# Reordering of the per-batch schedule in the first attention pass across the scalar, vector and tensor engines, with the routing work of earlier batches spread differently between the score blocks

A Trainium2 kernel in raw Bass, reviewed for correctness before it was run.

## The reference

~~~python
import numpy as np
import jax
import jax.numpy as jnp
def _softmax(x, axis=-1):
    return jax.nn.softmax(x, axis=axis)
def _gelu(x):
    return jax.nn.gelu(x, approximate=True)
def _silu(x):
    return jax.nn.silu(x)
def _sigmoid(x):
    return jax.nn.sigmoid(x)
def _layernorm(x, axis=-1, eps=1e-05):
    m = jnp.mean(x, axis=axis, keepdims=True)
    v = jnp.var(x, axis=axis, keepdims=True)
    return (x - m) / jnp.sqrt(v + eps)
def _scatter_add(tgt, idx, src, axis=0):
    return tgt.at[idx].add(src)
def _segment_sum(src, seg, n):
    return jax.ops.segment_sum(src, seg, n)
kernel_name = 'mk_hybrid_d1_jaxref_r8_e7793c'
def setup_inputs(seed: int=0):
    np.random.seed(seed)
    _w = jnp.asarray
    def _L0_attn_a_setup():
        import jax, jax.numpy as jnp
        import numpy as np
        D_MODEL = 128
        D_QK = 128
        NUM_HEADS = 16
        HEAD_DIM = D_QK // NUM_HEADS
        V_DIM = D_MODEL // NUM_HEADS
        B, S = (2, 256)
        key = jax.random.key(seed)
        ks = jax.random.split(key, 9)
        sc = 0.02
        return {'x': jax.random.normal(ks[0], (B, S, D_MODEL), dtype=jnp.float32), 'Wqk': jax.random.normal(ks[1], (D_MODEL, 2 * D_QK), dtype=jnp.float32) * sc, 'bqk': jax.random.normal(ks[2], (2 * D_QK,), dtype=jnp.float32) * sc, 'Wv': jax.random.normal(ks[3], (D_MODEL, D_MODEL), dtype=jnp.float32) * sc, 'bv': jax.random.normal(ks[4], (D_MODEL,), dtype=jnp.float32) * sc, 'Wn': jax.random.normal(ks[5], (D_MODEL, NUM_HEADS), dtype=jnp.float32) * sc, 'bn': jax.random.normal(ks[6], (NUM_HEADS,), dtype=jnp.float32) * sc, 'Wo': jax.random.normal(ks[7], (D_MODEL, D_MODEL), dtype=jnp.float32) * sc, 'bo': jax.random.normal(ks[8], (D_MODEL,), dtype=jnp.float32) * sc}
    _L0_attn_a_in = _L0_attn_a_setup()
    def _L0_attn_b_setup():
        import jax, jax.numpy as jnp
        import numpy as np
        D_MODEL = 128
        N_HEADS = 16
        key = jax.random.key(seed)
        ks = jax.random.split(key, 9)
        B, L, D = (4, 256, D_MODEL)
        s = 1.0 / np.sqrt(D)
        return {'x': jax.random.normal(ks[0], (B, L, D), dtype=jnp.float32), 'wq': jax.random.normal(ks[1], (D, D), dtype=jnp.float32) * s, 'bq': jnp.zeros((D,), dtype=jnp.float32), 'wk': jax.random.normal(ks[2], (D, D), dtype=jnp.float32) * s, 'bk': jnp.zeros((D,), dtype=jnp.float32), 'wv': jax.random.normal(ks[3], (D, D), dtype=jnp.float32) * s, 'bv': jnp.zeros((D,), dtype=jnp.float32), 'wo': jax.random.normal(ks[4], (D, D), dtype=jnp.float32) * s, 'bo': jnp.zeros((D,), dtype=jnp.float32)}
    _L0_attn_b_in = _L0_attn_b_setup()
    def _L0_ffn_setup():
        import math
        import jax, jax.numpy as jnp
        from jax import lax
        import numpy as np
        E = 16
        K = 2
        CF = 1.25
        key = jax.random.key(seed)
        k0, k1, k2, k3, k4 = jax.random.split(key, 5)
        B, S, D, H = (2, 256, 128, 128)
        scale = 0.02
        return {'x': jax.random.normal(k0, (B, S, D), dtype=jnp.float32), 'router_w': jax.random.normal(k1, (D, E), dtype=jnp.float32) * scale, 'gate_w': jax.random.normal(k2, (E, D, H), dtype=jnp.float32) * scale, 'up_w': jax.random.normal(k3, (E, D, H), dtype=jnp.float32) * scale, 'down_w': jax.random.normal(k4, (E, H, D), dtype=jnp.float32) * scale}
    _L0_ffn_in = _L0_ffn_setup()
    _d = {'L0_attn_a_x': _L0_attn_a_in['x'], 'L0_attn_a_Wqk': _L0_attn_a_in['Wqk'], 'L0_attn_a_bqk': _L0_attn_a_in['bqk'], 'L0_attn_a_Wv': _L0_attn_a_in['Wv'], 'L0_attn_a_bv': _L0_attn_a_in['bv'], 'L0_attn_a_Wn': _L0_attn_a_in['Wn'], 'L0_attn_a_bn': _L0_attn_a_in['bn'], 'L0_attn_a_Wo': _L0_attn_a_in['Wo'], 'L0_attn_a_bo': _L0_attn_a_in['bo'], 'L0_attn_b_wq': _L0_attn_b_in['wq'], 'L0_attn_b_bq': _L0_attn_b_in['bq'], 'L0_attn_b_wk': _L0_attn_b_in['wk'], 'L0_attn_b_bk': _L0_attn_b_in['bk'], 'L0_attn_b_wv': _L0_attn_b_in['wv'], 'L0_attn_b_bv': _L0_attn_b_in['bv'], 'L0_attn_b_wo': _L0_attn_b_in['wo'], 'L0_attn_b_bo': _L0_attn_b_in['bo'], 'L0_ffn_router_w': _L0_ffn_in['router_w'], 'L0_ffn_gate_w': _L0_ffn_in['gate_w'], 'L0_ffn_up_w': _L0_ffn_in['up_w'], 'L0_ffn_down_w': _L0_ffn_in['down_w']}
    _x0 = _d['L0_attn_a_x']
    _d['L0_attn_a_x'] = jax.random.normal(jax.random.fold_in(jax.random.key(seed), 1), (16, 512, 128), dtype=_x0.dtype)
    del _x0
    return _d
def reference(L0_attn_a_x, L0_attn_a_Wqk, L0_attn_a_bqk, L0_attn_a_Wv, L0_attn_a_bv, L0_attn_a_Wn, L0_attn_a_bn, L0_attn_a_Wo, L0_attn_a_bo, L0_attn_b_wq, L0_attn_b_bq, L0_attn_b_wk, L0_attn_b_bk, L0_attn_b_wv, L0_attn_b_bv, L0_attn_b_wo, L0_attn_b_bo, L0_ffn_router_w, L0_ffn_gate_w, L0_ffn_up_w, L0_ffn_down_w):
    def _L0_attn_a_ref(x, Wqk, bqk, Wv, bv, Wn, bn, Wo, bo):
        import jax, jax.numpy as jnp
        import numpy as np
        D_MODEL = 128
        D_QK = 128
        NUM_HEADS = 16
        HEAD_DIM = D_QK // NUM_HEADS
        V_DIM = D_MODEL // NUM_HEADS
        B, S = (2, 256)
        b, s, _ = x.shape
        qk = x @ Wqk + bqk
        v = x @ Wv + bv
        n = x @ Wn + bn
        qk = qk.reshape(b, s, 2, NUM_HEADS, HEAD_DIM)
        q, k = (qk[:, :, 0], qk[:, :, 1])
        v = v.reshape(b, s, NUM_HEADS, V_DIM)
        scores = jnp.einsum('bthd,bshd->bhts', q, k)
        mask = jnp.tril(jnp.ones((s, s), dtype=scores.dtype))
        n_exp = jnp.exp(jnp.transpose(n, (0, 2, 1)))
        attn = scores * mask / n_exp[:, :, :, None]
        ctx = jnp.einsum('bhts,bshd->bthd', attn, v)
        ctx = ctx.reshape(b, s, D_MODEL)
        return ctx @ Wo + bo
    def _L0_attn_b_ref(x, wq, bq, wk, bk, wv, bv, wo, bo):
        import jax, jax.numpy as jnp
        import numpy as np
        D_MODEL = 128
        N_HEADS = 16
        B, L, D = x.shape
        H = N_HEADS
        d_k = D // H
        scale = 1.0 / np.sqrt(d_k).astype(np.float32)
        def proj(w, b):
            return (x @ w.T + b).reshape(B, L, H, d_k).transpose(0, 2, 1, 3)
        Q = proj(wq, bq)
        K = proj(wk, bk)
        V = proj(wv, bv)
        scores = jnp.einsum('bhqd,bhkd->bhqk', Q, K) * scale
        u = min(L, max(1, int(np.log(L))))
        top_u = jax.lax.top_k(scores.max(axis=-1), u)[1]
        q_sel = jnp.take_along_axis(Q, top_u[..., None], axis=2)
        attn = jax.nn.softmax(jnp.einsum('bhud,bhkd->bhuk', q_sel, K) * scale, axis=-1)
        ctx = jnp.einsum('bhuk,bhkd->bhud', attn, V)
        bi = jnp.arange(B)[:, None, None]
        hi = jnp.arange(H)[None, :, None]
        padded = jnp.zeros((B, H, L, d_k), dtype=x.dtype).at[bi, hi, top_u].set(ctx)
        out = padded.transpose(0, 2, 1, 3).reshape(B, L, D)
        return out @ wo.T + bo
    def _L0_ffn_ref(x, router_w, gate_w, up_w, down_w):
        import math
        import jax, jax.numpy as jnp
        from jax import lax
        import numpy as np
        E = 16
        K = 2
        CF = 1.25
        B, S, D = x.shape
        xf = x.reshape(-1, D)
        T = B * S
        capacity = max(1, math.ceil(T * K / E * CF))
        Cbuf = K * capacity
        logits = xf @ router_w
        probs = jax.nn.softmax(logits, axis=-1)
        w, idx = lax.top_k(probs, K)
        oh = jax.nn.one_hot(idx, E, dtype=w.dtype)
        rank = jnp.cumsum(oh, axis=0) - oh
        myrank = jnp.sum(rank * oh, axis=-1)
        keep = myrank < capacity
        w = jnp.where(keep, w, 0.0)
        flat_e = idx.reshape(-1)
        flat_w = w.reshape(-1)
        keep_f = keep.reshape(-1)
        tok = jnp.repeat(jnp.arange(T, dtype=jnp.int32), K)
        ohk = jax.nn.one_hot(flat_e, E, dtype=jnp.int32) * keep_f[:, None].astype(jnp.int32)
        pos = jnp.cumsum(ohk, axis=0) - ohk
        slot = jnp.sum(pos * ohk, axis=-1)
        e_idx = jnp.where(keep_f, flat_e, E)
        dispatch = jnp.full((E + 1, Cbuf), T, dtype=jnp.int32).at[e_idx, slot].set(tok)
        wbuf = jnp.zeros((E + 1, Cbuf), dtype=w.dtype).at[e_idx, slot].set(flat_w)
        dispatch = dispatch[:E]
        wbuf = wbuf[:E]
        x_pad = jnp.concatenate([xf, jnp.zeros((1, D), xf.dtype)], axis=0)
        xe = x_pad[dispatch]
        gate = jnp.einsum('ecd,edh->ech', xe, gate_w)
        up = jnp.einsum('ecd,edh->ech', xe, up_w)
        hidden = jax.nn.silu(gate) * up
        out = jnp.einsum('ech,ehd->ecd', hidden, down_w)
        out = out * wbuf[:, :, None]
        combined = jnp.zeros((T + 1, D), dtype=xf.dtype).at[dispatch.reshape(-1)].add(out.reshape(-1, D))
        return combined[:T].reshape(B, S, D)
    x = L0_attn_a_x
    x = x + _L0_attn_a_ref(_layernorm(x, axis=-1), L0_attn_a_Wqk, L0_attn_a_bqk, L0_attn_a_Wv, L0_attn_a_bv, L0_attn_a_Wn, L0_attn_a_bn, L0_attn_a_Wo, L0_attn_a_bo)
    x = x + _L0_ffn_ref(_layernorm(x, axis=-1), L0_ffn_router_w, L0_ffn_gate_w, L0_ffn_up_w, L0_ffn_down_w)
    x = x + _L0_attn_b_ref(_layernorm(x, axis=-1), L0_attn_b_wq, L0_attn_b_bq, L0_attn_b_wk, L0_attn_b_bk, L0_attn_b_wv, L0_attn_b_bv, L0_attn_b_wo, L0_attn_b_bo)
    x = x + _L0_ffn_ref(_layernorm(x, axis=-1), L0_ffn_router_w, L0_ffn_gate_w, L0_ffn_up_w, L0_ffn_down_w)
    return x
_drawn_inputs = setup_inputs
def setup_inputs(seed=0):
    import zlib
    import numpy as np
    out = dict(_drawn_inputs(seed))
    spreads = {'L0_attn_b_bq': (0.0, 0.609),
     'L0_attn_b_bk': (0.0, 0.601),
     'L0_attn_b_bv': (0.0, 0.743),
     'L0_attn_b_bo': (0.0, 0.1)}
    factors = {'L0_attn_a_bn': 8.0,
     'L0_attn_a_bo': 2.681,
     'L0_ffn_router_w': 8.0,
     'L0_ffn_gate_w': 8.0,
     'L0_ffn_up_w': 8.0,
     'L0_ffn_down_w': 8.0}
    for name, (base, spread) in spreads.items():
        noise = np.random.default_rng([zlib.crc32(name.encode()), seed]).standard_normal(out[name].shape)
        drawn = base * np.exp(spread * noise) if base else spread * noise
        out[name] = jnp.asarray(drawn.astype(out[name].dtype))
    for name, factor in factors.items():
        out[name] = (out[name] * factor).astype(out[name].dtype)
    return out
~~~

## The kernel before

This version passed the check below.

Parts that the change does not touch are left out, as marked.

~~~python
from contextlib import ExitStack
import concourse.bass as bass
from concourse import mybir
F32 = mybir.dt.float32
BF16 = mybir.dt.bfloat16
I32 = mybir.dt.int32
U32 = mybir.dt.uint32
ALU = mybir.AluOpType
ACT = mybir.ActivationFunctionType
AX = mybir.AxisListType
P = 128
D = 128
H = 16
DH = D // H
GH = 4
NG = H // GH
E = 16
K = 2
B = 16
SEQ = 512
TB = SEQ // P
T = B * SEQ
NT = T // P
CAP = -(-T * K * 5 // (E * 4))
UT = 2
UR = UT * P
SPAN = K * CAP + UR
GU = 2
GT = GU * UT
NX = 4
FIRST = (0, 0, B // 2)
LAST = (B, B // 2, B)
UNITS = tuple(-(-((b1 - b0) * SEQ * K // UR + E - 1) // (GU * NX)) * GU * NX for b0, b1 in zip(FIRST, LAST))
GRP = tuple(n // GU for n in UNITS)
GBASE = (0, GRP[0], GRP[0] + GRP[1])
TABLE = max(UNITS)
DUMMY = E * SPAN
UNSENT = DUMMY + UR
ZROW = tuple(n * UR for n in UNITS)
SEND2 = 3 * B // 2
MID = B // 2
TOPU = 6
QG = P // NG
UA = TB * NG
RING = 3
PAIRS = TB * H // 2
HALF = SEQ // 2
LOWEST = -3.0e38
SLOTU = 8
EPS = 1e-5
SCALE = float(DH) ** -0.5
CALLS = B + 3
LNMAX = -(-K * CAP // UR)
def build(nc, w, out):
    ctx = ExitStack()
    with ctx:
        def sb(name, shape, dt=F32):
            return ctx.enter_context(nc.sbuf_tensor(name, shape, dt))
        def pb(name):
            return ctx.enter_context(nc.psum_tensor(name, [P, 512], F32))
        def sem(name):
            return ctx.enter_context(nc.semaphore(name))
        dispA = nc.dram_tensor("dispA", [DUMMY + UR, D], F32).ap()
        dispB = nc.dram_tensor("dispB", [DUMMY + UR, D], F32).ap()
        disp = (dispA, dispA, dispB)
        ybuf0 = nc.dram_tensor("ybuf0", [ZROW[0] + P, D], F32).ap()
        ybufA = nc.dram_tensor("ybufA", [ZROW[1] + P, D], F32).ap()
        ybufB = nc.dram_tensor("ybufB", [ZROW[2] + P, D], F32).ap()
# ... lines 69 to 195 left out
        VSTEP = D + DH
# ... lines 197 to 212 left out
        pair = [ctx.enter_context(nc.psum_tensor(f"pair{i}", [P, 2, 512], F32)) for i in range(RING)]
# ... lines 214 to 231 left out
        WLOADS = 20
        def settle(eng):
            eng.sem_inc(s["settled"], 1)
        AHEAD = 16
# ... lines 236 to 265 left out
        BLANK = 16 * (5 + E)
        ZEROED = (16 * (5 + E), 16 * (5 + 3 * E), 16 * (5 + 3 * E))
# ... lines 268 to 272 left out
        def _(sp):
# ... lines 274 to 316 left out
            def experts(seg):
# ... lines 318 to 325 left out
                for h in range(2):
                    sp.wait_ge(s[f"sent{h}"], 16 * TB * K * (LAST[seg] + (B if seg else 0)) // 2)
                if seg == 1:
                    sp.wait_ge(s["bsc_done"], 2 * PAIRS * (B - 1))
# ... lines 330 to 361 left out
        def _(pool):
# ... lines 363 to 418 left out
            def fetch(g, h):
                pool.wait_ge(s["slg_ready"], g + 1)
                settle(pool)
                for j in range(TB * K):
                    pool.indirect_dma_start(
                        out=yg[h][:, j, :], out_offset=None, in_=ybuf[0 if g < B else 1 if g < SEND2 else 2],
                        in_offset=bass.IndirectOffsetOnAxis(ap=slg[h][:, j:j + 1], axis=0),
                    ).then_inc(s[f"got{h}"], 16)
# ... lines 427 to 445 left out
            def masked_v(b, h, c, first=False):
                pool.wait_ge(s["tok_ready"], 2 * b + 2)
                if not first:
                    pool.wait_ge(s["pv_done"], (b - 1) * UA + GH * (c + 1))
                dst = vm[:, c, :].rearrange("p (j x) -> p j x", x=VSTEP)[:, :, 0:D].rearrange(
                    "p j (g y) -> p j g y", y=GH * DH)[:, :, :, 0:DH]
                src = toks[h][:, c, D:2 * D].rearrange("p (g j d) -> p j g d", g=NG, j=GH)
                pool.tensor_copy(dst, src).then_inc(s["vm_ready"], 1)
            def attention_a(b, u, h, last=True, next=True, fetch=True, before=True):
# ... lines 455 to 481 left out
            def key_differences(n, k):
                pool.wait_ge(s["bkT_ready"], n + 1)
                pool.tensor_tensor(kTs[k][:, SEQ:], kTs[k][:, 0:HALF], kTs[k][:, HALF:SEQ], ALU.subtract).then_inc(s["kdiff_done"], 1)
            def normed(b, n, dst, kind, q, call):
                pool.wait_ge(s["rstd_ready"], call + 1)
                at = slice(q * TB, q * TB + TB)
                pool.tensor_tensor(dst[:, :, :], xs[:, tiles_of(b), :], rstd[:, at].unsqueeze(2).to_broadcast([P, TB, D]),
# ... lines 489 to 492 left out
            def body(b, u, h, x, last=True, next=True, fetch_=True, before=True):
                if not next:
                    for g in range(NX):
                        copies(1, g)
# ... lines 497 to 508 left out
                if last:
                    normed(b - 1, b - 1 + B, xnf[1 - h], "ffn", 0, b + 2 + CALLS)
                if fetch_:
                    normed(b + 2, b + 2 + B, xnb[(x + 2) % 4], "att", int(last), b + 2 + CALLS)
# ... lines 513 to 516 left out
            for g in range(GRP[1]):
# ... lines 518 to 523 left out
                if g == 10:
                    normed(B - 1, 2 * B - 1, xnf[1], "ffn", 0, B + 2 + CALLS)
                if g == 15:
                    send(2 * B - 1, B - 1, 1)
# ... lines 528 to 537 left out
        def _(act):
# ... lines 539 to 542 left out
            act.wait_ge(s["wnr"], 2)
            def turned(n, kind, dst, src=bank[0]):
                act.wait_ge(s[kind + "_tp_done"], n + 1)
                act.activation(dst[:, :], src[:, :], ACT.Copy).then_inc(s[kind + "_xT_ready"], 1)
            def apply_norm(b, n, dst, kind, q, call):
                act.wait_ge(s["rstd_ready"], call + 1)
                if kind == "ffn":
                    act.wait_ge(s["xnf_free"], n + 1)
                for j in range(TB):
                    at = q * TB + j
                    last = act.activation(dst[:, j, :], xs[:, b * TB + j, :], ACT.Identity, bias=nmr[:, at:at + 1],
                                          scale=rstd[:, at:at + 1])
                last.then_inc(s[kind + "_xn_ready"], 1)
            def route_exp(g):
                act.wait_ge(s["lsub_done"], g + 1)
                act.activation(lexp[:, :, :], lsub[:, :, :], ACT.Exp).then_inc(s["lexp_done"], 1)
            act.wait_ge(s["consts3"], 1)
            def log_scale(b):
                act.wait_ge(s["n_done"], b + 1)
                act.activation(einv[:, :], bank[3][:, :], ACT.Exp, bias=cols[:, 2:3], scale=-1.0).then_inc(s["einv_ready"], 1)
            def keys_turns(b, h):
                act.wait_ge(s["k_done"], b + 1)
                act.activation(kTs[h][:, 0:SEQ], bank[3][:, :], ACT.Identity, bias=cols[:, 1:2]).then_inc(s["kT_ready"], 1)
                act.wait_ge(s["qT_ready"], b + 1)
                for j in range(GH):
                    last = act.activation(apart[h][:, j, :], qTs[h][:, :], ACT.Copy, scale=inturn[:, j:j + 1])
                last.then_inc(s["turns_ready"], 1)
            def context_a(b):
                act.wait_ge(s["pv_done"], b * UA + UA)
                act.activation(ctxT[:, :], bank[1][:, :], ACT.Copy).then_inc(s["ctxT_ready"], 1)
            def attention_a(b, u, h, last=True, next=True, fetch=True, before=True):
                if before:
                    route_exp(b - 2)
                if last:
                    context_a(b - 1)
                if next:
                    turned(b + 1, "att", xnT, bank[3])
                    log_scale(b + 1)
                if last:
                    apply_norm(b - 1, b - 1, xnf[1 - h], "ffn", 0, b + 2)
                if next:
                    keys_turns(b + 1, 1 - h)
                if fetch:
                    apply_norm(b + 2, b + 2, xna, "att", int(last), b + 2)
                if last:
                    turned(b - 1, "ffn", xfT)
            apply_norm(0, 0, xna, "att", 0, 0)
            turned(0, "att", xnT, bank[3])
            log_scale(0)
            keys_turns(0, 0)
            apply_norm(1, 1, xna, "att", 0, 1)
            each_batch_b(act, attention_a)
            route_exp(B - 2)
            context_a(B - 1)
            apply_norm(B - 1, B - 1, xnf[1], "ffn", 0, B + 2)
            turned(B - 1, "ffn", xfT)
            route_exp(B - 1)
            def experts(seg, pieces=None):
                base, G = GBASE[seg], GRP[seg]
                def xT(g):
                    act.wait_ge(s["xe_tp"], g + 1 + base)
                    act.activation(xeT[g % 2][:, :, :].rearrange("p j d -> p (j d)"), (bank[2] if seg else bank[0])[:, :],
                                   ACT.Copy).then_inc(s["xeT_ready"], 1)
                def silu(g):
                    act.wait_ge(s["gu_done"], g + 1 + base)
                    act.activation(sg[g % 2][:, :, :].rearrange("p j n -> p (j n)"), bank[3 + 2 * (g % 2)][:, :],
                                   ACT.Silu).then_inc(s["silu_done"], 1)
                def copies(g, ex):
                    act.wait_ge(s["y_done"], base + g - NX + 1)
                    for u in range(GU):
                        last = act.activation(unit_w[g % NX][:, u, :], f_w[:, bass.ds(ex[u], 1), :].rearrange("p a n -> p (a n)"),
                                              ACT.Copy)
                    last.then_inc(s["unit_w_act"], 1)
                if seg == 0:
                    clear_tails(act, seg, range(E // 2, E))
                xT(0)
                ex = ()
                for g in range(G):
                    if g + 1 < G:
                        xT(g + 1)
                    silu(g)
                    if seg == 2 and 2 <= g < G - 2:
# ... lines 625 to 662 left out
            def body(b, u, h, x, last=True, next=True, fetch=True, before=True):
                for n in range(PAIRS):
# ... lines 665 to 667 left out
                    if before and n == 5:
                        turned(b - 2 + B, "ffn", xfT)
                    if next and n == 7:
                        turned(b + 1 + B, "att", xnT)
                    if before and n == 9:
                        route_exp(b - 2 + B)
# ... lines 674 to 687 left out
            act.activation(voutb[:, :], bank[1][:, 0:D], ACT.Copy).then_inc(s["voutb_done"], 1)
            turned(B, "att", xnT)
            masked_q(0, 0)
            keys(0, 0)
            each_four(act, body)
            def pieces(g):
                if g == 0:
                    largest(B - 1)
                if g == 1:
                    turned(2 * B - 2, "ffn", xfT)
                if g == 2:
                    selected_x(B - 1)
# ... lines 700 to 706 left out
                if g == 12:
                    turned(2 * B - 1, "ffn", xfT)
                if g == 13:
                    route_exp(2 * B - 1)
# ... lines 711 to 713 left out
        def _(dve):
            dve.sem_inc(s["y_ready"], 1)
            dve.sem_inc(s["rk_done"], 1)
            dve.wait_ge(s["consts2"], 1)
            dve.tensor_reduce(headof[:, :], headpos[:, :, :], AX.X, ALU.add).then_inc(s["headof_done"], 1)
# ... lines 719 to 723 left out
            def batch_stats(q, b):
                for j in range(TB):
                    last = dve.bn_stats(st[:, q * TB + j, :], xs[:, b * TB + j, :])
                return last
            def row_stats(call, batches):
                for q, b in enumerate(batches):
                    last = batch_stats(q, b)
                last.then_inc(s["stats"], 1)
            def row_aggregates(call, W):
                dve.wait_ge(s["stats"], call + 1)
                for j in range(W):
                    last = dve.bn_aggr(mv[:, j, :], st[:, j, :])
                last.then_inc(s["moments"], 1)
            def row_moments(call, W):
                row_aggregates(call, W)
                first_guess(call, W)
            def first_guess(call, W):
                dve.wait_ge(s["moments"], call + 1)
                dve.tensor_scalar(lnv[:, 0:W], mv[:, 0:W, 1], EPS, None, ALU.add).then_inc(s["rs"], 1)
                dve.tensor_scalar(lnh[:, 0:W], mv[:, 0:W, 1], EPS, -0.5, ALU.add, ALU.mult)
                dve.wait_ge(s["rs"], call * 11 + 1)
                dve.tensor_scalar(lny[0][:, 0:W].bitcast(I32), lnv[:, 0:W].bitcast(I32), -0.5, float(0x5f3759df),
                                  ALU.mult, ALU.add).then_inc(s["rs"], 1)
            def newton(call, W, steps):
                for r in steps:
                    y, z = lny[r % 2], (lny[1 - r % 2] if r < 2 else rstd)
                    dve.wait_ge(s["rs"], call * 11 + 2 + 3 * r)
                    dve.tensor_tensor(lnt[:, 0:W], y[:, 0:W], y[:, 0:W], ALU.mult).then_inc(s["rs"], 1)
                    dve.wait_ge(s["rs"], call * 11 + 3 + 3 * r)
                    dve.tensor_tensor(lnu[:, 0:W], lnt[:, 0:W], lnh[:, 0:W], ALU.mult).then_inc(s["rs"], 1)
                    dve.wait_ge(s["rs"], call * 11 + 4 + 3 * r)
                    dve.scalar_tensor_tensor(out=z[:, 0:W], in0=lnu[:, 0:W], scalar=1.5, in1=y[:, 0:W],
                                             op0=ALU.add, op1=ALU.mult).then_inc(s["rs"], 1)
            def row_shift(call, W):
                dve.wait_ge(s["rs"], call * 11 + 11)
                dve.scalar_tensor_tensor(out=nmr[:, 0:W], in0=mv[:, 0:W, 0], scalar=-1.0, in1=rstd[:, 0:W],
                                         op0=ALU.mult, op1=ALU.mult).then_inc(s["rstd_ready"], 1)
            def norm(call, *batches, parts=range(5)):
                W = len(batches) * TB
                if 0 in parts:
                    row_stats(call, batches)
                if 1 in parts:
                    row_moments(call, W)
                if 2 in parts:
                    newton(call, W, (0,))
                if 3 in parts:
                    newton(call, W, (1,))
                if 4 in parts:
                    newton(call, W, (2,))
                    row_shift(call, W)
            def route_max(g, at):
                lg = at[:, 0:TB * E].rearrange("p (t e) -> p t e", e=E)
# ... lines 776 to 778 left out
                dve.tensor_tensor(lsub[:, :, :], lg, lmax[:, :].unsqueeze(2).to_broadcast([P, TB, E]),
                                  ALU.subtract).then_inc(s["lsub_done"], 1)
            def route_best(g):
                dve.wait_ge(s["lexp_done"], g + 1)
                for j in range(TB):
                    last = dve.max(top8[:, j, :], lexp[:, j, :])
                last.then_inc(s["top_done"], 1)
                dve.tensor_reduce(lsum[:, :], lexp[:, :, :], AX.X, ALU.add).then_inc(s["lsum_done"], 1)
            def route_which(g):
                dve.wait_ge(s["top_done"], g + 1)
                for j in range(TB):
                    last = dve.max_index(top8i[:, j, :], top8[:, j, :], lexp[:, j, :])
                last.then_inc(s["topi_done"], 1)
            def route_choice(g):
                dve.wait_ge(s["lsum_done"], g + 1)
                dve.reciprocal(linv[:, :], lsum[:, :]).then_inc(s["linv_done"], 1)
# ... lines 795 to 802 left out
                last.then_inc(s["oneh_done"], 1)
            def route_counts(g):
                dve.wait_ge(s["oneh_done"], g + 1)
                dve.tensor_reduce(ohnew[:, :], oneh[:, :, :, :].rearrange("p t k e -> p (k e) t"), AX.X,
                                  ALU.add).then_inc(s["ohnew_done"], 1)
                dve.tensor_scalar(sbase[:, :, :], topf[:, :, :], float(SPAN), None, ALU.mult).then_inc(s["sbase_done"], 1)
                if g >= SEND2:
# ... lines 810 to 812 left out
                    dve.tensor_reduce(left[:, :, :].rearrange("p t k -> p (t k)"), leftoh[:, :, :], AX.X,
                                      ALU.add).then_inc(s["lefts"], 1)
            def route_top(g):
                route_best(g)
                route_which(g)
                route_choice(g)
                route_counts(g)
            def route_ranks(g, at):
                dve.wait_ge(s["rank_done"], g + 1)
# ... lines 822 to 825 left out
                dve.wait_ge(s["rkoh_done"], g + 1)
                dve.tensor_reduce(rank[:, :, :].rearrange("p t k -> p (t k)"), rkoh[:, :, :], AX.X, ALU.add).then_inc(s["rk_done"], 1)
            def route_kept(b, g):
                dve.wait_ge(s["rk_done"], g + 2)
                if g >= SEND2:
                    dve.wait_ge(s["lefts"], 2 * (g - SEND2) + 2)
                    dve.tensor_tensor(keep[:, :, :], rank[:, :, :], left[:, :, :], ALU.is_lt)
                else:
                    dve.tensor_scalar(keep[:, :, :], rank[:, :, :], float(CAP), None, ALU.is_lt)
                dve.tensor_tensor(soff[:, :, :], rank[:, :, :], ksign[:, :, :], ALU.mult).then_inc(s["soff_done"], 1)
# ... lines 836 to 857 left out
            def scaled_q(b, h):
                dve.wait_ge(s["einv_ready"], b + 1)
                dve.wait_ge(s["q_done"], b + 1)
                dve.scalar_tensor_tensor(out=qTs[h][:, :], in0=bank[0][:, :], scalar=cols[:, 0:1], in1=einv[:, :],
                                         op0=ALU.add, op1=ALU.mult).then_inc(s["qT_ready"], 1)
            def k_and_v(b, h, half):
                dve.wait_ge(s["kv_done"], 2 * b + half + 1)
                dve.tensor_tensor(toks[h][:, 2 * half:2 * half + 2, :], bank[3][:, :].rearrange("p (t n) -> p t n", t=2),
                                  a_kvb[:, :].unsqueeze(1).to_broadcast([P, 2, 2 * D]), ALU.add).then_inc(s["tok_ready"], 1)
            def masked_scores(b, n, first):
                if not (first and n < 2 * NG):
                    dve.wait_ge(s["pv_done"], b * UA + n - 2 * NG + 1)
                dve.wait_ge(s["sc_done"], b * UA + n + 1)
                dve.tensor_tensor(pT[n % (2 * NG)][:, :, :], bank[4 + n % 4].rearrange("p (j t) -> p j t", j=GH),
                                  causal[:, :].unsqueeze(1).to_broadcast([P, GH, P]), ALU.mult).then_inc(s["pT_ready"], 1)
            def masked_state(b, c):
                dve.wait_ge(s["state_done"], b * (TB - 1) + c + 1)
                dve.tensor_tensor(stm[c][:, :].rearrange("p (h d) -> p h d", h=H),
                                  bank[2][:, 0:D].rearrange("p (h d) -> p h d", h=H),
                                  headof[:, :].unsqueeze(2).to_broadcast([P, H, DH]), ALU.mult).then_inc(s["stm_ready"], 1)
            def residual_a(b):
                dve.wait_ge(s["bias_added"], b + 1)
                dve.wait_ge(s["o_done"], b + 1)
                xb = xs[:, tiles_of(b), :]
                dve.tensor_tensor(xb, xb, bank[0][:, :].rearrange("p (t d) -> p t d", t=TB), ALU.add).then_inc(s["x1_ready"], 1)
                dve.wait_ge(s["x1_ready"], b + 1)
            def attention_a(b, u, h, last=True, next=True, fetch=True, before=True):
                call = b + 2
                W = TB * (int(last) + int(fetch))
                if fetch:
                    dve.wait_ge(s[f"x_in{h}"], 16 * (u + 2))
                    fresh = batch_stats(int(last), b + 2)
                    if not last:
                        fresh.then_inc(s["stats"], 1)
                for g in range(NG):
                    masked_scores(b, g, not last)
                if before:
                    route_top(b - 2)
                masked_state(b, 0)
                if last:
                    residual_a(b - 1)
                    batch_stats(0, b - 1).then_inc(s["stats"], 1)
                for g in range(NG):
                    masked_scores(b, NG + g, not last)
                row_moments(call, W)
                newton(call, W, range(3))
                row_shift(call, W)
                if before:
                    route_ranks(b - 2, bank[0])
                for g in range(NG):
                    masked_scores(b, 2 * NG + g, not last)
                if next:
                    scaled_q(b + 1, 1 - h)
                masked_state(b, 1)
                if before:
                    route_kept(b - 2, b - 2)
                    route_slots(b - 2, b - 2, h)
                for g in range(NG):
                    masked_scores(b, 3 * NG + g, not last)
                if next:
                    k_and_v(b + 1, 1 - h, 0)
                masked_state(b, 2)
                if next:
                    k_and_v(b + 1, 1 - h, 1)
                if last:
                    route_max(b - 1, bank[0])
            dve.wait_ge(s["x_in0"], 16)
            norm(0, 0)
            scaled_q(0, 0)
            for half in range(2):
                k_and_v(0, 0, half)
            dve.wait_ge(s["x_in1"], 16)
            norm(1, 1)
            each_batch_b(dve, attention_a)
            b = B - 2
            route_top(b)
            route_rows(b, b, 0, bank[0])
            b = B - 1
            residual_a(b)
            norm(B + 2, b)
            route_max(b, bank[0])
            route_top(b)
            route_rows(b, b, 1, bank[0])
            links = [0]
            def link(ins):
                links[0] += 1
                ins.then_inc(s["tb"], 1)
                dve.wait_ge(s["tb"], links[0])
            def table_counts(seg, at):
                new = at[:, 0:K * E].rearrange("p (k e) -> p k e", k=K)
                dve.wait_ge(s["counts_done"], seg + 1)
                if seg == 2:
                    link(dve.tensor_tensor(cnt[:, :, :], new, capleft[:, :, :], ALU.min))
                else:
                    link(dve.tensor_scalar(cnt[:, :, :], new, float(CAP), None, ALU.min))
                dve.memset(ohsum[:, :], 0.0)
                dve.tensor_tensor(tailf[:, :], ebase[:, :], cnt[:, 1, :], ALU.add)
                link(dve.tensor_tensor(ntok[:, :], cnt[:, 0, :], cnt[:, 1, :], ALU.add))
                if seg == 1:
                    dve.tensor_scalar(capleft[:, :, :], cnt[:, :, :], -1.0, float(CAP), ALU.mult, ALU.add)
# ... lines 958 to 984 left out
            def table_slots(seg, part=range(3)):
                cols = slice(FIRST[seg] * TB * K, LAST[seg] * TB * K)
                n = (LAST[seg] - FIRST[seg]) * TB * K
                if 0 in part:
                    dve.wait_ge(s["w_ready"], LAST[seg] + (B if seg else 0))
                    link(dve.tensor_tensor(whose[:, 0:n, :], expt[:, cols].unsqueeze(2).to_broadcast([P, n, E]),
                                           eiota[:, :].unsqueeze(1).to_broadcast([P, n, E]), ALU.is_equal))
# ... lines 992 to 1160 left out
            def pieces(g):
# ... lines 1162 to 1168 left out
                if g == 3:
                    selected_q(b)
                    route_top(b - 1 + B)
                if g == 4:
                    selected_max(b)
# ... lines 1174 to 1188 left out
                if g == 14:
                    route_top(b + B)
                if g == 15:
                    route_rows(b, b + B, 1, bank[1])
# ... lines 1193 to 1212 left out
            EARLY = (GRP[2] - 4) // 3
# ... lines 1214 to 1223 left out
        def _(pe):
            def turn(n, kind, src, dst=bank[0]):
                pe.wait_ge(s[kind + "_xn_ready"], n + 1)
                for j in range(TB):
                    last = pe.transpose(dst[:, j * P:(j + 1) * P], src[:, j, :], ident[:, :])
                last.then_inc(s[kind + "_tp_done"], 1)
            def logits(g, lg):
                pe.wait_ge(s["ffn_xT_ready"], g + 1)
                for j in range(TB):
                    last = pe.matmul(lg[:, j * E:(j + 1) * E], xfT[:, j * P:(j + 1) * P], rt_w[:, :], start=True, stop=True)
                last.then_inc(s["logits_done"], 1)
            def ranks(g, lg):
                pe.wait_ge(s["oneh_done"], g + 1)
                KE = K * E
# ... lines 1238 to 1257 left out
            def project_kv(b, half):
                if half:
                    pe.wait_ge(s["tok_ready"], 2 * b + 1)
                else:
                    pe.wait_ge(s["kT_ready"], b + 1)
                for j in range(2):
# ... lines 1264 to 1266 left out
                last.then_inc(s["kv_done"], 1)
            def scores_a(b, h, c, first):
                if not (first and c == 0):
                    pe.wait_ge(s["pT_ready"], b * UA + NG * c)
                for g in range(NG):
                    at = slice(QG * g, QG * (g + 1))
                    pe.matmul(bank[4 + g][:, :].rearrange("p (j t) -> p j t", j=GH), kTs[h][at, c * P:(c + 1) * P],
                              apart[h][at, :, c * P:(c + 1) * P], start=True, stop=True).then_inc(s["sc_done"], 1)
            def state(b, h, c):
                if c:
                    pe.wait_ge(s["stm_ready"], b * (TB - 1) + c)
                else:
                    pe.wait_ge(s["tok_ready"], 2 * b + 2)
                pe.matmul(bank[2][:, 0:D], toks[h][:, c, 0:D], toks[h][:, c, D:2 * D], start=(c == 0), stop=True,
                          skip_group_check=True).then_inc(s["state_done"], 1)
            def values(b, h, c):
                if c:
                    pe.wait_ge(s["stm_ready"], b * (TB - 1) + c)
                    pe.matmul(bank[1][:, c * P:(c + 1) * P], stm[c - 1][:, :], qTs[h][:, c * P:(c + 1) * P],
                              start=True, stop=False, skip_group_check=True)
                pe.wait_ge(s["pT_ready"], b * UA + NG * (c + 1))
                pe.wait_ge(s["vm_ready"], b * TB + c + 1)
                for j in range(GH):
                    for g in range(NG):
                        at = QG * g
                        last = pe.matmul(bank[1][at:at + QG, c * P:(c + 1) * P], vm[:, c, j * P + at:j * P + at + QG],
                                         pT[c % 2 * NG + g][:, j, :], start=(c == 0 and j == 0), stop=(j == GH - 1),
                                         skip_group_check=True)
                        if j == GH - 1:
                            last.then_inc(s["pv_done"], 1)
            def out_a(b):
                pe.wait_ge(s["ctxT_ready"], b + 1)
                for j in range(TB):
                    last = pe.matmul(bank[0][:, j * D:(j + 1) * D], ctxT[:, j * P:(j + 1) * P], a_wo[:, :], start=True, stop=True)
                last.then_inc(s["o_done"], 1)
            def attention_a(b, u, h, last=True, next=True, fetch=True, before=True):
                pe.wait_ge(s["kT_ready"], b + 1)
                pe.wait_ge(s["turns_ready"], b + 1)
                scores_a(b, h, 0, not last)
                if last:
                    values(b - 1, 1 - h, TB - 1)
                state(b, h, 0)
                if next:
                    turn(b + 1, "att", xna, bank[3])
                if last:
                    if before:
                        pe.wait_ge(s["lsub_done"], b - 1)
                    out_a(b - 1)
                scores_a(b, h, 1, not last)
                if last:
                    pe.wait_ge(s["ctxT_ready"], b)
                values(b, h, 0)
                if next:
                    project_n(b + 1)
                if before:
                    pe.wait_ge(s["x1_ready"], b)
                    ranks(b - 2, bank[0])
                scores_a(b, h, 2, not last)
                state(b, h, 1)
                if next:
                    if before:
                        pe.wait_ge(s["rk_done"], b)
                    elif last:
                        pe.wait_ge(s["x1_ready"], b)
                    project_q(b + 1)
                values(b, h, 1)
                if next:
                    project_k(b + 1)
                scores_a(b, h, 3, not last)
                state(b, h, 2)
                if next:
                    project_kv(b + 1, 0)
                if last:
                    if next:
                        pe.wait_ge(s["qT_ready"], b + 2)
                    turn(b - 1, "ffn", xnf[1 - h])
                values(b, h, 2)
                if next:
                    project_kv(b + 1, 1)
                if last:
                    logits(b - 1, bank[0])
            turn(0, "att", xna, bank[3])
            project_n(0)
            project_q(0)
            project_k(0)
            for half in range(2):
                project_kv(0, half)
            each_batch_b(pe, attention_a)
            values(B - 1, 1, TB - 1)
            ranks(B - 2, bank[0])
            pe.wait_ge(s["rk_done"], B)
            out_a(B - 1)
            turn(B - 1, "ffn", xnf[1])
            logits(B - 1, bank[0])
            ranks(B - 1, bank[0])
            def counts(seg, at):
                pe.wait_ge(s["ohsum_done"], LAST[seg] + (B if seg else 0))
                pe.matmul(at[:, 0:K * E], onesb[:, :], ohsum[:, :], start=True, stop=True).then_inc(s["counts_done"], 1)
            def table_rows(seg, at):
                pe.wait_ge(s["tb"], 17 * seg + 11)
                for n, src in enumerate((trow, texpc)):
                    last = pe.matmul(at[0:1, n * TABLE:(n + 1) * TABLE], src[:, 0:1], ident[:, 0:TABLE], start=True, stop=True)
                last.then_inc(s["table_done"], 1)
            def experts(seg, pieces=None):
                base, G = GBASE[seg], GRP[seg]
                if seg == 0:
                    pe.wait_ge(s["w_in2"], 16 * 11)
                def turn_x(g):
                    r = g % NX
                    pe.wait_ge(s[f"xe_in{r}"], ((base + g) // NX + 1) * 16 * GU)
                    pe.wait_ge(s["xeT_ready"], g + base)
                    for j in range(GT):
                        last = pe.transpose((bank[2] if seg else bank[0])[:, j * P:(j + 1) * P], xe[r][:, j, :], ident[:, :])
                    last.then_inc(s["xe_tp"], 1)
                def gate_up(g):
                    h, r = g % 2, g % NX
                    pe.wait_ge(s["xeT_ready"], g + 1 + base)
                    pe.wait_ge(s["unit_w_ready"], min(g, NX - 1 if seg == 2 else g) + 1 + base)
                    if seg == 2 and g >= NX:
                        pe.wait_ge(s["unit_w_act"], g - NX + 1)
# ... lines 1387 to 1419 left out
            def scores(b, h, n, first):
                t, j, a = n // (H // 2), n % (H // 2) // 2, n % 2
                for q in range(2):
                    if n >= RING:
                        pe.wait_ge(s["bmax_done"], 2 * (b * PAIRS + n - RING) + q + 1)
                    elif not first:
                        pe.wait_ge(s["bmax_done"], 2 * (b * PAIRS - (PAIRS - 1 - n) % RING) + q - 1)
                    at = slice(QG * (2 * a + q), QG * (2 * a + q + 1))
# ... lines 1428 to 1472 left out
            def body(b, u, h, x, last=True, next=True, fetch=True, before=True):
                pe.wait_ge(s["bkT_ready"], b + 1)
                pe.wait_ge(s["kdiff_done"], b + 1)
                for n in range(PAIRS):
                    scores(b, h, n, not last)
                    if last and n == 3:
                        if before:
                            pe.wait_ge(s["rk_done"], b + B - 1)
                        if b == MID + 2:
                            pe.wait_ge(s["tables"], 3)
# ... lines 1483 to 1485 left out
                    if before and n == 5:
                        pe.wait_ge(s["mTs_done"], b)
                        turn(b - 2 + B, "ffn", xnf[h])
                    if before and n == 7:
                        logits(b - 2 + B, bank[1])
                    if next and n == 7:
                        if before:
                            pe.wait_ge(s["ffn_xT_ready"], b + B - 1)
                        elif last:
                            pe.wait_ge(s["mTs_done"], b)
                        turn(b + 1 + B, "att", xnb[(x + 1) % 4])
                    if last and n == 9:
                        if before:
# ... lines 1499 to 1526 left out
                    if b in (MID + 1, MID + 2) and n == 29:
                        pe.wait_ge(s["rk_done"], b + B)
                        if b == MID + 1:
                            counts(1, bank[0])
# ... lines 1531 to 1538 left out
            def pieces(g):
                b = B - 1
                if g == 0:
                    pe.wait_ge(s["rk_done"], 2 * B - 1)
                    turn_largest(b, 1)
                if g == 1:
# ... lines 1545 to 1565 left out
                if g == 12:
                    pe.wait_ge(s["rk_done"], 2 * B)
                    turn(b + B, "ffn", xnf[1])
                if g == 13:
# ... lines 1570 to 1580 left out
_NAMES = {"x": "L0_attn_a_x", "a_Wv": "L0_attn_a_Wv", "a_bv": "L0_attn_a_bv",
# ... lines 1582 to 1585 left out
_TURNED = {"b_wqT": "L0_attn_b_wq", "b_wkT": "L0_attn_b_wk", "b_wvT": "L0_attn_b_wv", "b_woT": "L0_attn_b_wo"}
def kernel(**inputs):
# ... lines 1588 to 1595 left out
    w = {n: nc.dram_tensor("in_" + n, a.shape, mybir.dt.from_np(a.dtype), kind="ExternalInput").ap() for n, a in arrays.items()}
    out = nc.dram_tensor("out", (B, SEQ, D), F32, kind="ExternalOutput").ap()
# ... lines 1598 to 1601 left out
~~~

## The change

The change shortens the chain that paces one batch of the first attention pass. Score masking for the second block goes ahead of the residual, and the routing steps of batch b-2 are split so that only the first part precedes it. The next batch's q, k and turned q are produced before the layernorm of batch b-1, and the slot computation of batch b-2 moves to the end. The feed-forward transpose and logits of b-1 become the last tensor-engine work of the batch, and the arithmetic stays the same.

~~~diff
--- before.py
+++ after.py
@@ -577,16 +577,15 @@
                     context_a(b - 1)
                 if next:
                     turned(b + 1, "att", xnT, bank[3])
                     log_scale(b + 1)
+                if next:
+                    keys_turns(b + 1, 1 - h)
                 if last:
                     apply_norm(b - 1, b - 1, xnf[1 - h], "ffn", 0, b + 2)
-                if next:
-                    keys_turns(b + 1, 1 - h)
+                    turned(b - 1, "ffn", xfT)
                 if fetch:
                     apply_norm(b + 2, b + 2, xna, "att", int(last), b + 2)
-                if last:
-                    turned(b - 1, "ffn", xfT)
             apply_norm(0, 0, xna, "att", 0, 0)
             turned(0, "att", xnT, bank[3])
             log_scale(0)
             keys_turns(0, 0)
@@ -891,35 +890,40 @@
                         fresh.then_inc(s["stats"], 1)
                 for g in range(NG):
                     masked_scores(b, g, not last)
                 if before:
-                    route_top(b - 2)
+                    route_best(b - 2)
+                    route_which(b - 2)
                 masked_state(b, 0)
+                for g in range(NG):
+                    masked_scores(b, NG + g, not last)
                 if last:
                     residual_a(b - 1)
+                if before:
+                    route_choice(b - 2)
+                    route_counts(b - 2)
+                if last:
                     batch_stats(0, b - 1).then_inc(s["stats"], 1)
-                for g in range(NG):
-                    masked_scores(b, NG + g, not last)
-                row_moments(call, W)
-                newton(call, W, range(3))
-                row_shift(call, W)
                 if before:
                     route_ranks(b - 2, bank[0])
                 for g in range(NG):
                     masked_scores(b, 2 * NG + g, not last)
+                masked_state(b, 1)
                 if next:
                     scaled_q(b + 1, 1 - h)
-                masked_state(b, 1)
+                row_moments(call, W)
+                newton(call, W, range(3))
+                row_shift(call, W)
+                if next:
+                    k_and_v(b + 1, 1 - h, 0)
+                for g in range(NG):
+                    masked_scores(b, 3 * NG + g, not last)
+                masked_state(b, 2)
+                if next:
+                    k_and_v(b + 1, 1 - h, 1)
                 if before:
                     route_kept(b - 2, b - 2)
                     route_slots(b - 2, b - 2, h)
-                for g in range(NG):
-                    masked_scores(b, 3 * NG + g, not last)
-                if next:
-                    k_and_v(b + 1, 1 - h, 0)
-                masked_state(b, 2)
-                if next:
-                    k_and_v(b + 1, 1 - h, 1)
                 if last:
                     route_max(b - 1, bank[0])
             dve.wait_ge(s["x_in0"], 16)
             norm(0, 0)
@@ -1317,34 +1321,34 @@
                     pe.wait_ge(s["ctxT_ready"], b)
                 values(b, h, 0)
                 if next:
                     project_n(b + 1)
+                scores_a(b, h, 2, not last)
+                state(b, h, 1)
                 if before:
                     pe.wait_ge(s["x1_ready"], b)
                     ranks(b - 2, bank[0])
-                scores_a(b, h, 2, not last)
-                state(b, h, 1)
+                values(b, h, 1)
                 if next:
                     if before:
                         pe.wait_ge(s["rk_done"], b)
                     elif last:
                         pe.wait_ge(s["x1_ready"], b)
                     project_q(b + 1)
-                values(b, h, 1)
-                if next:
                     project_k(b + 1)
                 scores_a(b, h, 3, not last)
                 state(b, h, 2)
                 if next:
                     project_kv(b + 1, 0)
-                if last:
-                    if next:
-                        pe.wait_ge(s["qT_ready"], b + 2)
-                    turn(b - 1, "ffn", xnf[1 - h])
                 values(b, h, 2)
                 if next:
                     project_kv(b + 1, 1)
                 if last:
+                    if next:
+                        pe.wait_ge(s["qT_ready"], b + 2)
+                    else:
+                        pe.wait_ge(s["rk_done"], b)
+                    turn(b - 1, "ffn", xnf[1 - h])
                     logits(b - 1, bank[0])
             turn(0, "att", xna, bank[3])
             project_n(0)
             project_q(0)
~~~

## The check

The check is the build for the chip, then a run in the instruction-level simulator with its race detector on. The run must end, and the outputs must be finite and agree with the reference within bounds. The ways it can end:

A. it passes
B. a data race: two accesses to the same memory (SBUF, PSUM or DRAM) that nothing orders, a PSUM bank conflict among them
C. a semaphore race: a wait that different increments can meet, or an increment or clear that is not ordered with a wait and can change what the wait sees
D. deadlock or hang: instructions wait on each other for ever, whether the build finds the cycle, the simulator stops, or the run times out
E. NaN or inf turns up in an output or on the way
F. wrong values: finite, but they differ from the reference by more than the check allows
G. a read of memory that was never written or still holds another tile's data, or an access out of bounds
H. the build refuses the kernel: no space, an operand or instruction that the hardware rules do not allow, or a check of the builder such as low-precision accumulation
I. the chip stops the program with an error

## The review, before the run

Only program order moves inside the three `attention_a` bodies, apart from one new `rk_done` wait. The questions are whether a wait now depends on something later on its own chain, and whether an ordering that used to be implied is lost.

**bank[0], the most shared bank.** The new tensor order is `out_a(b-1)`, `ranks(b-2)`, `project_q(b+1)`, `turn(b-1,"ffn")`, `logits(b-1)`.
- `out_a` follows `lsub_done >= b-1`. At b=1 it is covered by `turns_ready >= 2`.
- `ranks` follows `x1_ready >= b`.
- `project_q` follows `rk_done >= b`. The counter starts at 1, so `route_ranks(b-2)` brings it to exactly b. At b=1 it follows `x1_ready >= 1`.
- `turn` follows `qT_ready >= b+2`. At b=15 it uses the new `rk_done >= 15`, reached by `route_ranks(13)` in the same trip.
- `logits` follows `ffn_xT_ready >= b`.

Every handover has a wait.

**bank[3].** The order is transpose, n, k, kv half 0, kv half 1.
- `kT_ready >= b+2` and `tok_ready >= 2b+3` guard the kv halves.
- The next trip's `turn` follows `state(b+1,·,0)`, which waits for `tok_ready >= 2b+4`.
- The wait inside `project_k` is not shown. The old code needed an explicit wait there too, since nothing between n and k implied the `einv` read.

**Deadlock, one full trip.**
- Masks 4..7 need `scores_a(b,1)`, which needs masks 0..3 and `out_a`; neither needs the residual.
- The residual needs `o_done` and `bias_added`. `route_choice` and `route_counts` follow, and `ranks` needs `route_choice`.
- `scores_a(b,2)` and `state(b,1)` come before `ranks`. They need `pT_ready >= 16b+8` and `stm_ready >= 3b+1`, both issued earlier on the vector engine.
- `route_ranks` precedes masks 8..11 and `masked_state(b,1)`, then `scaled_q`. `project_q` needs only `route_ranks` and `values(b,1)`.
- `k_and_v(b+1,0)` needs `project_kv(b+1,0)`. That follows `scores_a(b,3)` (`16b+12`) and `state(b,2)` (`3b+2`), both fed before it.
- Scalar: `keys_turns` needs `k_done` and `qT_ready`. `apply_norm` then needs `rstd_ready >= b+3`, produced just after `scaled_q`.
- `turned(b-1,"ffn")` blocks until the last tensor block. Nothing before that block needs later scalar work.

The chain closes without a cycle.

**rstd and nmr reuse.** Call b+3 overwrites what the scalar engine reads for call b+2.
- The att norm of b+2 is now the last scalar step. The next trip's `turn(b+2,"att")` waits for it before `scores_a(b+1,1)`. Masks 4..7 wait for those scores, and `newton` comes later.
- In trip 15 there was no att norm in trip 14. The ffn norm is ordered through `turn`, `logits` and `route_max`.

**Counts.**
- `stats` rises once per call in all cases: `fresh.then_inc` only when `last` is false, otherwise `batch_stats(0, b-1)`.
- `rs` still rises 11 per call, in call order.

**Other buffers found safe.**
- `pT[n % 8]`: the wait `b*UA + n - 7` is unchanged.
- `stm[2]` is rewritten after `state_done >= 3b+3`, which follows `values(b-1,·,3)`.
- `qTs[1-h]`, `apart[1-h]` and `toks[1-h]`: their last readers in batch b-1 precede `q_done`, `k_done` and `kv_done` of b+1.
- `xna` is rewritten after `att_tp_done >= b+2`. `xfT` is rewritten after `ffn_tp_done >= b`.
- `lsub` and `lexp`: `lsub_done` and `lexp_done` still alternate.
- The split of `route_top` keeps each step's own wait (`top_done`, `lsum_done`, `oneh_done`).

**PSUM bits.** The Trainium skill's page "PSUM — Partial Sum Buffer" says a `first_mm` write clears written bits for its whole bank in the quadrants it touches. `state` accumulates in bank[2], and no moved matmul writes there. `values` owns bank[1]. Accumulation is unaffected.

**Least trust: the hidden Pool body.** Slots for b-2 now appear after `k_and_v(b+1,1)`. They therefore depend on `values(b,2)`, hence on `vm_ready >= 4b+3`. A Pool order with the send ahead of `masked_v(b,·,2)` would hang; so would Pool work on the one-hot counts placed before the bias of b-1. The old schedule already forced bias before send and `masked_v(b,·,0)` before send. `masked_v` waits only on early events, so issuing all four first is the natural order. The counts appear to be consumed on the vector and tensor engines.

Numerics, shapes and dtypes do not change.

Chances: A 86%, B 4%, C 1%, D 6%, E 0.5%, F 1%, G 0.5%, H 0.5%, I 0.5%.

Forecast: A

## The result

The version passed the check. It also gave the right result on a Trainium2 chip.

## An earlier try

An earlier version of this change gave wrong values:

~~~text
output 0 (16, 512, 128): relative error 2.796e-01 (under 2e-2 is asked for); farthest at (10, 483, 32): 6.793652057647705 for 23.269309997558594
~~~

From that version to this one:

~~~diff
--- before.py
+++ after.py
@@ -897,22 +897,22 @@
                 for g in range(NG):
                     masked_scores(b, NG + g, not last)
                 if last:
                     residual_a(b - 1)
                 if before:
                     route_choice(b - 2)
                     route_counts(b - 2)
                 if last:
                     batch_stats(0, b - 1).then_inc(s["stats"], 1)
+                if before:
+                    route_ranks(b - 2, bank[0])
                 for g in range(NG):
                     masked_scores(b, 2 * NG + g, not last)
-                if before:
-                    route_ranks(b - 2, bank[2])
                 masked_state(b, 1)
                 if next:
                     scaled_q(b + 1, 1 - h)
                 row_moments(call, W)
                 newton(call, W, range(3))
                 row_shift(call, W)
                 if next:
                     k_and_v(b + 1, 1 - h, 0)
                 for g in range(NG):
@@ -1319,38 +1319,40 @@
                 scores_a(b, h, 1, not last)
                 if last:
                     pe.wait_ge(s["ctxT_ready"], b)
                 values(b, h, 0)
                 if next:
                     project_n(b + 1)
                 scores_a(b, h, 2, not last)
                 state(b, h, 1)
                 if before:
-                    ranks(b - 2, bank[2])
+                    pe.wait_ge(s["x1_ready"], b)
+                    ranks(b - 2, bank[0])
+                values(b, h, 1)
                 if next:
-                    if last:
+                    if before:
+                        pe.wait_ge(s["rk_done"], b)
+                    elif last:
                         pe.wait_ge(s["x1_ready"], b)
                     project_q(b + 1)
-                values(b, h, 1)
-                if next:
                     project_k(b + 1)
                 scores_a(b, h, 3, not last)
                 state(b, h, 2)
                 if next:
                     project_kv(b + 1, 0)
                 values(b, h, 2)
                 if next:
                     project_kv(b + 1, 1)
                 if last:
                     if next:
                         pe.wait_ge(s["qT_ready"], b + 2)
                     else:
-                        pe.wait_ge(s["x1_ready"], b)
+                        pe.wait_ge(s["rk_done"], b)
                     turn(b - 1, "ffn", xnf[1 - h])
                     logits(b - 1, bank[0])
             turn(0, "att", xna, bank[3])
             project_n(0)
             project_q(0)
             project_k(0)
             for half in range(2):
                 project_kv(0, half)
             each_batch_b(pe, attention_a)
~~~

## Which parts matter

Each of these was run through the same check:

- the change without its part at lines 581 to 588 (from `if last:`) of the kernel before: passed the check
- the change without its part at lines 895 to 911 (from `route_top(b - 2)`) of the kernel before: deadlocked ("DeadlockException: Deadlock detected! / simulate(): machine quiescent with 22 timeline(s) still parked — deadlock: /   core 0 I-12065: parked on SemWait { wait: SyncWait { sync_type: semaphore, id: 187, ant_name: Some("sc_done"), wait_mode: sem_ge_imm, wait_value: Some(17), wait_reg: None }, receive_overhead_ns: 7 }")
- the change without its part at lines 1339 to 1347 (from `if last:`) of the kernel before: passed the check

## Why

The change moves program order inside the three `attention_a` bodies. It holds because each bank handover that is shown still has a wait and no new wait depends on later work of its own chain.

**ranks and the running state.** `state` accumulates in bank[2] across a trip, with `start=(c == 0)`. `ranks(b - 2, bank[0])` now falls between `state(b, h, 1)` and `state(b, h, 2)`, but in another bank.

The earlier try made the same move with bank[2] and got wrong values, 2.796e-01. Its accesses were ordered. `masked_state(b, 1)` came after `route_ranks`, which waits for `rank_done`, and `state(b, h, 2)` waits for `stm_ready` at 3b+2. No race was reported there; the comparison caught it.

A mechanism that fits is in the Trainium skill's "PSUM — Partial Sum Buffer": a matmul with `first_mm` clears the written bits of the whole bank in its quadrants. `state(b, h, 2)` would then overwrite, and `stm[2]` would lose chunks 0 and 1. The farthest error, row 483, lies in chunk 3 (384 to 511), which reads `stm[2]`. Later layers mix rows, so that is only consistent. The columns and flags inside `ranks` are not shown, so a plain overwrite of columns 0 to 127 also fits.

**bank[0].** `ranks` follows `pe.wait_ge(s["x1_ready"], b)`, so the residual has read `out_a`. `project_q` follows `rk_done >= b`, and `turn` follows `qT_ready >= b + 2`. `logits` follows the scalar copy through `ffn_xT_ready`. The next `out_a` follows `lsub_done`.

In trip 15 the new `rk_done` wait guards `turn`. Without the part at 1339 to 1347, which holds that wait and the later `turn`, the check passed. In that older place `scores_a(b, h, 3)` already stands earlier and waits for masks 8 to 11. Those masks follow `route_ranks`, whose `rkoh_done` wait holds the vector engine. Dropping only the wait from the final order is not run.

**Scalar order.** Without the part at 581 to 588 the check passed. The trip's `rstd_ready` depends neither on `keys_turns(b + 1, ...)` nor on the keys it writes, so the ffn norm may stand on either side. The new order there concerns schedule, not correctness.

**The deadlock with 895 to 911 left out.** The added copies of the fourth mask block, `masked_state(b, 2)` and both `k_and_v(b + 1, ...)` sit directly after line 911's removal, while their old copies are removed from 915 on. If that later removal stayed, the vector program had neither copy. That run's program is not printed, but the wait fits.

- `masked_scores` waits for b·16 + n + 1. The value 17 means b=1, n=0.
- On the tensor engine, `project_kv(1, 1)` of trip 0 stands before `scores_a(1, h, 0, ...)` of trip 1.
- On the vector engine, `k_and_v(b + 1, 1 - h, 0)` would stand in trip 0, before `masked_scores(1, 0, ...)`.
- The vector engine then waits for trip 1's scores. The tensor engine waits for `tok_ready >= 3`, while only the two `k_and_v(0, ...)` ever increment it.

Only one of 22 parked timelines is printed, so the tensor engine's place is inferred. A missing producer would explain this run; the run does not show that the full old vector order would deadlock with the new tensor order. That is not run.

**rstd and nmr.** In a trip with `fetch`, the last scalar norm feeds the next trip's `turn(..., "att", ...)`, which stands before `scores_a(b, h, 1, ...)`. Masks 4 to 7 and then `newton` follow those scores.

The Pool body and several helpers are left out above, so their orders rest on the pass alone.

## On a chip

This version also gave the right result on a Trainium2 chip. The check counts a PSUM bank conflict as a data race, and the version passed it. The Trainium skill's "PSUM — Partial Sum Buffer" says the chip does not arbitrate such an overlap: it raises an error and may return wrong data. How often the chip run was repeated is not shown.

## The review in hindsight

The forecast was right. The deciding step was "`state` accumulates in bank[2], and no moved matmul writes there", joined with the bank[0] handover list. Taken literally the step leaves out `state(b, h, 1)`, which is moved and writes bank[2], but the order among the `state` matmuls is kept. The earlier try differs at that point, and in the waits and places that go with it: it put `ranks` in bank[2] and returned wrong values with no race reported. Checking the bank that is open for accumulation, besides the waits, was what this change needed.

The deadlock trace was also sound. It showed that the waits inside `scores_a(b,2)` and `state(b,1)` are met by earlier vector work, and that `scores_a(b,3)` and `state(b,2)`, which stand ahead of `project_kv(b+1,0)`, are fed before `k_and_v(b+1,0)`.

One point could have gone further. For trip 15 the review rests on "the new `rk_done >= 15`". It did not note that `scores_a(b, h, 3, ...)`, through `pT_ready` and masks 8 to 11, already places `turn` after `route_ranks`. The run without that part passed, which agrees. The doubt about the hidden Pool order was fairly marked, and the pass closes it.

## What to carry to other kernels

When a matmul is moved between the steps of an accumulation, check which bank it writes as well as its waits. A matmul with `first_mm` clears the written bits of the whole bank in its quadrants, and a fully ordered program can then return wrong values with no race reported. When a block of code is moved, treat its removal and its insertion as one edit: here, leaving out one part of the change ended in a deadlock whose wait value fits a lost producer. Turning a wait value back into trip and step, as 17 = 1·16 + 0 + 1, finds where an engine stopped.
